# A change to a kernel

A Trainium2 kernel in raw Bass. Each change is traced through the code before it is run; then its result is given, and at the end why.

## The inputs

The reference program's inputs, by name, type and shape:

~~~text
x: float32 [50000, 160]
src: int32 [25000]
dst: int32 [25000]
edge_attr_10: float32 [25000, 10]
edge_attr_16: float32 [25000, 16]
edge_attr_4: float32 [25000, 4]
edge_attr_8: float32 [25000, 8]
node_vec1: float32 [50000, 1]
node_vec1_n2: float32 [50000, 1]
node_vec1_n3: float32 [50000, 1]
L0_gnn_W_sc_s: float32 [64, 64]
L0_gnn_W_sc_v: float32 [32, 32]
L0_gnn_W1_s: float32 [64, 64]
L0_gnn_W1_v: float32 [32, 32]
L0_gnn_W2_s: float32 [96, 64]
L0_gnn_W2_v: float32 [96, 32]
L0_gnn_W3: float32 [96, 1]
L0_gnn_fcW1: float32 [8, 64]
L0_gnn_fcW2: float32 [64, 192]
L1_gnn_W_si0: float32 [64, 64]
L1_gnn_W_si1: float32 [32, 32]
L1_gnn_W_l1_0: float32 [64, 64]
L1_gnn_W_l1_1: float32 [32, 32]
L1_gnn_W_l2_00: float32 [64, 64]
L1_gnn_W_l2_10: float32 [32, 64]
L1_gnn_W_l2_01: float32 [64, 32]
L1_gnn_W_l2_11: float32 [32, 32]
L1_gnn_W_fc1: float32 [10, 100]
L1_gnn_W_fc2: float32 [100, 192]
L2_gnn_Wfc1: float32 [16, 64]
L2_gnn_Wfc2: float32 [64, 192]
L2_gnn_Wsc0: float32 [64, 64]
L2_gnn_Wsc1: float32 [32, 32]
L2_gnn_Wl1_0: float32 [64, 64]
L2_gnn_Wl1_1: float32 [32, 32]
L2_gnn_Wl2_s: float32 [96, 64]
L2_gnn_Wl2_v: float32 [96, 32]
L2_gnn_Wa: float32 [96, 1]
L3_gnn_Ws_sc_a: float32 [64, 64]
L3_gnn_Wv_sc_a: float32 [32, 32]
L3_gnn_Ws_sc_c: float32 [64, 64]
L3_gnn_Wv_sc_c: float32 [32, 32]
L3_gnn_Ws_l1_a: float32 [64, 64]
L3_gnn_Wv_l1_a: float32 [32, 32]
L3_gnn_Ws_l1_c: float32 [64, 64]
L3_gnn_Wv_l1_c: float32 [32, 32]
L3_gnn_W_fc1: float32 [10, 100]
L3_gnn_W_fc2: float32 [100, 192]
L3_gnn_Ws_l2_a: float32 [96, 96]
L3_gnn_Wv_l2_a: float32 [96, 96]
L3_gnn_Ws_l2_c: float32 [96, 96]
L3_gnn_Wv_l2_c: float32 [96, 96]
L3_gnn_Ws_l3: float32 [96, 64]
L3_gnn_Wv_l3: float32 [96, 32]
~~~

## The kernel

This version passes the check below. Parts that the changes do not touch are left out, as marked.

~~~python
import numpy as np
import concourse.bass as bass
from concourse import mybir
from contextlib import ExitStack
N_NODES, N_EDGES = 50000, 25000
S, V = 64, 32
F = S + 3 * V
XW = F + 4
P = 128
BT = 4
NBLK = 100
NP = NBLK * BT * P
NPAIR = 98
NT = 2 * NPAIR
EP = NT * P
EA = 38
RING = 4
AW = 2 + F
AW3 = 2 * F
# ... lines 20 to 23 left out
C_S, C_X = float(np.sin(np.pi / 8.0)), float(np.cos(np.pi / 8.0))
EPS = 1e-5
# ... lines 26 to 31 stand in the diff
    dict(rad=8, at=4, hid=64, silu=True, hs=r(8), w=r(64), fs=r(64), fv=r(32), sc=r(64), scv=r(32),
         conv=r(10) * r(96), extra=0.1 * r(10) * r(96), groups=1),
    dict(rad=10, at=12, hid=100, silu=False, hs=r(10), w=float(np.sqrt(2.0)) * r(100), fs=r(64), fv=r(32),
         sc=r(64), scv=r(32), conv=0.5 * 0.25 * r(96), extra=1.0, groups=1),
# ... lines 36 to 48 left out
def back(k, turn, lag):
    return (k - lag) % RING, turn + (k - lag) // RING
def steps(eng, first, last, steady, body):
    lo, hi = steady
    for q in range(first, lo):
        body(q, q % RING, q // RING)
    with eng.Fori(0, (hi - lo) // RING) as i:
        for k in range(RING):
            body(i * RING + (lo + k), k, i + lo // RING)
    for q in range(hi, last):
        body(q, q % RING, q // RING)
def within(q, lo, hi):
    return lo <= q < hi if isinstance(q, int) else True
def wait(eng, sem, value):
    if isinstance(value, int) and value <= 0:
        return
    eng.wait_ge(sem, value)
def alone(eng, passed):
    eng.sem_inc(passed, 1)
def build(nc, nodes, pairs, eattr, w, out):
    f32, i32 = mybir.dt.float32, mybir.dt.int32
    ALU, ACT, AX = mybir.AluOpType, mybir.ActivationFunctionType, mybir.AxisListType
    ctx = ExitStack()
    with ctx:
        def sb(name, shape, dt=f32):
            return ctx.enter_context(nc.sbuf_tensor(name, shape, dt))
        def sem(name):
            return ctx.enter_context(nc.semaphore(name))
# ... lines 77 to 80 left out
        agg3 = nc.dram_tensor("aggregates_3", (NP, AW3), f32, kind="Internal").ap()
# ... lines 82 to 85 left out
        same_all = sb("same_all", [P, EP])
        meta_all = sb("meta_all", [P, NPAIR, 16])
# ... lines 88 to 101 stand in the diff
        sidx = sb("sidx", [P, RING, 2])
        xg = sb("xg", [P, RING, 2, XC])
        xT = sb("xT", [P, 2, 512])
# ... lines 105 to 107 left out
        msg = sb("msg", [P, 2, 2, 4, MR])
        dprod = sb("dprod", [P, 2, 3, 32])
# ... lines 110 to 129 stand in the diff
        pairs0 = part(0, 512).bitcast(i32)
        prev0 = part(512, 512).bitcast(i32)
# ... lines 132 to 151 left out
        sort_pair = arena[:, 7020:7022].bitcast(i32)
        sort_attr = arena[:, 7024:7024 + EA]
# ... lines 154 to 160 stand in the diff
        dcol_turned = sem("dcol_turned")
        copied, sort_dma, pos_ready, sort_io, sort_chain = (sem("copied"), sem("sort_dma"), sem("pos_ready"),
                                                            sem("sort_io"), sem("sort_chain"))
        ranks_free = sem("ranks_free")
        bcast_in, scattered, iota_ready = sem("bcast_in"), sem("scattered"), sem("iota_ready")
        records_ready = sem("records_ready")
        stage_zero, rows_in, attr_in0, stage_in = sem("stage_zero"), sem("rows_in"), sem("attr_in0"), sem("stage_in")
# ... lines 168 to 174 left out
        zeroed, zeroed3 = sem("zeroed"), sem("zeroed3")
        meta_in, ea_in, sidx_in = sems("meta_in", RING), sems("ea_in", RING), sems("sidx_in", RING)
        gathered, spread = sems("gathered", RING), sems("spread", RING)
        turned, turned_out = sem("turned"), sem("turned_out")
        h_ready, h_act, f_ready, w_ready = sem("h_ready"), sem("h_act"), sem("f_ready"), sem("w_ready")
        y_ready, wy_ready, dprod_ready, msg_ready = sem("y_ready"), sem("wy_ready"), sem("dprod_ready"), sem("msg_ready")
        fa_out, f_summed = sem("fa_out"), sem("f_summed")
# ... lines 182 to 194 stand in the diff
        EDGE_STEADY, POOL_STEADY = (4, 96), (8, 96)
        NODE_STEADY = (4, NBLK)
# ... lines 197 to 200 left out
        def node_count(l, b):
            return b + (l * NBLK + 1)
        def node_slot(l, turn):
            return turn + (l * (NBLK // RING) + 1)
        block = ctx.enter_context(nc.Block())
        N_ROWS_IN, N_STAGE = 5, 0
        def weight_loads():
            g = lambda n: w[n]
            loads = []
            for l, L in enumerate(LAYERS):
                names = [
# ... lines 212 to 220 left out
                    dict(fc1='L3_gnn_W_fc1', fc2='L3_gnn_W_fc2', s=['L3_gnn_Ws_l1_a', 'L3_gnn_Ws_l1_c'],
                         v=['L3_gnn_Wv_l1_a', 'L3_gnn_Wv_l1_c'], cs=['L3_gnn_Ws_sc_a', 'L3_gnn_Ws_sc_c'],
                         cv=['L3_gnn_Wv_sc_a', 'L3_gnn_Wv_sc_c'], l2s=None, l2v=None, ex=None),
                ][l]
                st = STAGE[l]
                loads.append((fc1[l][100:100 + L["rad"], :], g(names['fc1'])))
# ... lines 227 to 241 stand in the diff
                        row += g(n).shape[0]
                    row = 1
# ... lines 244 to 258 left out
            return loads
        STAGE, col = [], 0
# ... lines 261 to 267 stand in the diff
            STAGE.append(st)
        assert col <= 4096
        LOADS = weight_loads()
        flat = lambda ap: ap.rearrange("e c -> (e c)")
# ... lines 272 to 275 left out
        def _(sp):
# ... lines 277 to 302 left out
            for l in range(4):
                L = LAYERS[l]
                def edge_loads(q, k, turn):
                    if within(q, 0, NPAIR):
                        pair = (NPAIR - 1) - q
                        if not isinstance(q, int):
                            pair = sp.snap(pair)
                        ea = rec_attr.rearrange("(q t p) c -> p q t c", t=2, p=P)
                        wait(sp, msg_ready, edge_count(l, q - RING))
                        alone(sp, passed["sp"])
                        sp.dma_start(meta[:, k, :], meta_all[:, bass.ds(pair, 1), :]
                                     .rearrange("p o c -> p (o c)")).then_inc(meta_in[k], 16)
                        sp.dma_start(xg[:, k, :, XW:XW + L["rad"]],
                                     ea[:, bass.ds(pair, 1), :, L["at"]:L["at"] + L["rad"]]
                                     .rearrange("p o t c -> p (o t) c")).then_inc(ea_in[k], 16)
                    if within(q, 4, NPAIR + 4):
                        pair = (NPAIR + 3) - q
                        if not isinstance(q, int):
                            pair = sp.snap(pair)
                        if l or within(q, 8, NPAIR + 8):
                            kk, tt = back(k, turn, 8)
                            wait(sp, spread[kk], slot_count(l, kk, tt) * 32)
                            alone(sp, passed["sp"])
                        sp.dma_start(sidx[:, k, :], meta_all[:, bass.ds(pair, 1), 2:4]
# ... lines 327 to 337 stand in the diff
                for k in range(RING):
                    sp.wait_ge(spread[k], 32 * slot_uses[k] * (l + 1))
# ... lines 340 to 346 stand in the diff
                    sp.dma_start(abuf[:, k].rearrange("p t c -> p (t c)"),
                                 arows[bass.ds(b, 1)].rearrange("o p c -> (o p) c")).then_inc(a_in[k], 16)
# ... lines 349 to 356 stand in the diff
            gp.wait_ge(ident_a, 1)
            gp.affine_select(out=ident[:, :], in_=ident[:, :], compare_op=ALU.not_equal, fill=1.0, base=0,
                             pattern=[[-1, P]], channel_multiplier=1).then_inc(ident_ready, 1)
            gp.dma_start(rec_pairs.rearrange("(q e) c -> q (e c)", q=P), pairs.rearrange("(q e) c -> q (e c)", q=P)).then_inc(copied, 16)
# ... lines 361 to 385 left out
            for l in range(4):
                def edge_moves(q, k, turn):
# ... lines 388 to 394 left out
                    if within(q, 6, NPAIR + 6):
                        kk, tt = back(k, turn, 6)
                        gp.wait_ge(tot_out, edge_count(l, q - 6))
                        gp.wait_ge(sidx_in[kk], slot_count(l, kk, tt) * 16)
                        alone(gp, passed["gp"])
                        for t in range(2):
                            at = bass.IndirectOffsetOnAxis(ap=sidx[:, kk, t:t + 1].bitcast(i32), axis=0)
                            gp.indirect_dma_start(agg if l < 3 else agg3, at, tot[:, kk, t, 0:aw[l]], None,
                                                  bounds_check=NP - 1, oob_is_err=False).then_inc(spread[kk], 16)
# ... lines 404 to 473 stand in the diff
            pe.wait_ge(viol_ready, 1)
            nc.tensor.matmul(bank[0][0:1, 0:1], viol, ones[0:NPAIR, 0:1], start=True, stop=True).then_inc(viol_summed, 1)
# ... lines 476 to 504 left out
            for l in range(4):
# ... lines 506 to 510 left out
                def edge_products(q, k, turn):
# ... lines 512 to 562 left out
                        second_map(1)
# ... lines 564 to 575 stand in the diff
                            last = nc.tensor.matmul(bank[2][:, t * 192:(t + 1) * 192], hT[0:L["hid"], k2, t * P:(t + 1) * P],
# ... lines 577 to 582 left out
                pe.wait_ge(msg_ready, edge_count(l, NPAIR - 1))
# ... lines 584 to 614 stand in the diff
            act.wait_ge(meta_ready, 1)
            act.wait_ge(weights_ready, 1)
            for l in range(4):
                L = LAYERS[l]
                G = L["groups"]
                fb = [bank[3], bank[3]] if G == 1 else [bank[3], bank[4]]
# ... lines 621 to 668 left out
                def node_copies(b, k, turn):
                    if within(b, 0, NBLK):
                        base = b * 2 + 2 * l * NBLK
# ... lines 672 to 691 stand in the diff
            def link(ins):
                count[0] += 1
                ins.then_inc(chain, 1)
# ... lines 695 to 701 stand in the diff
            nc.vector.tensor_copy(dst0, pairs0.rearrange("q (e c) -> q e c", c=2)[:, :, 1])
# ... lines 703 to 706 left out
            nc.vector.tensor_scalar(flag, bank[0][0:1, 0:1], 0.5, None, ALU.is_gt).then_inc(flag_ready, 1)
# ... lines 708 to 778 left out
            dve.engine_nop().then_inc(meta_ready, 1)
            dve.wait_ge(stage_in, 16 * len(LOADS))
            scaled = lambda to, of, c: nc.vector.tensor_scalar(to, of, float(c), None, ALU.mult)
            for l, L in enumerate(LAYERS):
                st, hid, G = STAGE[l], L["hid"], L["groups"]
                scaled(fc2[l][:, 0:160], stage[0:hid, st['fc2']:st['fc2'] + 160], L["w"])
# ... lines 785 to 795 stand in the diff
                        scaled(w2[l][:, t, 0:1], stage[0:MR, o:o + 1], L["extra"])
# ... lines 797 to 817 left out
            for l in range(4):
                L = LAYERS[l]
                G = L["groups"]
                def edge_vectors(q, k, turn):
# ... lines 822 to 849 left out
                    else:
                        dve.wait_ge(fa_out, q + 1)
                        for t in range(2):
                            last = nc.vector.scalar_tensor_tensor(out=fsum[:, k2, t, :], in0=bank[3 + t][:, F:2 * F],
# ... lines 854 to 866 left out
                    dve.wait_ge(dprod_ready, edge_count(l, q))
# ... lines 868 to 944 stand in the diff
    a = {n: np.asarray(v) for n, v in inputs.items()}
    rows = lambda n, fill=0: np.full((n, 1), fill)
# ... lines 947 to 950 left out
    pairs = np.stack([np.concatenate([a["src"], np.zeros(pad, np.int32)]),
                      np.concatenate([a["dst"], np.full(pad, N_NODES, np.int32)])], axis=1)
# ... lines 953 to 963 left out
~~~

## The check

Each version is built for the chip and then run in the instruction-level simulator with its race detector on. The run must end, and the outputs must be finite and agree with the reference within bounds. A version can fail by a data race, a semaphore race, a deadlock, NaN or inf, wrong values, a read of memory that it has not written, or a refusal by the build. The simulator fills memory that was never written with NaN and refuses most reads of bytes that still belong to an earlier tile.

## Change 1, to the kernel above

~~~diff
--- before.py
+++ after.py
@@ -26,6 +26,7 @@
 SORT_COLS = 784
 TWO_PI_HI = 6.28125
 TWO_PI_LO = float(2 * np.pi - 6.28125)
+GUESS = float(0x5f3759df)
 ROUND = 12582912.0
 r = lambda n: float(1.0 / np.sqrt(float(n)))
 LAYERS = [
@@ -88,14 +89,16 @@
         dst_col = sb("dst_col", [P, NPAIR, 2])
         ident = sb("ident", [P, P])
         ones = sb("ones", [P, 1])
-        eps = sb("eps", [P, 1])
+        half_pi = sb("half_pi", [P, 1])
         zeros = sb("zeros", [P, 2025])
         fc1 = [sb(f"fc1_{l}", [P, L["hid"]]) for l, L in enumerate(LAYERS)]
         fc2 = [sb(f"fc2_{l}", [L["hid"], 192]) for l, L in enumerate(LAYERS)]
         w1s = [sb(f"w1s_{l}", [S, L["groups"] * S]) for l, L in enumerate(LAYERS)]
         w1v = [sb(f"w1v_{l}", [96, L["groups"] * 96]) for l, L in enumerate(LAYERS)]
-        scs = [sb(f"scs_{l}", [S, L["groups"] * S]) for l, L in enumerate(LAYERS)]
-        scv = [sb(f"scv_{l}", [96, L["groups"] * 96]) for l, L in enumerate(LAYERS)]
+        sc_head = [sb(f"sc_head_{l}", [P, F]) for l in range(3)]
+        sc_tail = [sb(f"sc_tail_{l}", [P, 96]) for l in range(3)]
+        scs3 = sb("scs_3", [S, 2 * S])
+        scv3 = sb("scv_3", [96, 2 * 96])
         aw = [AW, AW, AW, AW3]
         w2 = [sb(f"w2_{l}", [MR, 2, aw[l]]) for l in range(4)]
         meta = sb("meta", [P, RING, 16])
@@ -110,20 +113,22 @@
         fsum = sb("fsum", [P, 2, 2, F])
         aggT = sb("aggT", [MR, 2, 512])
         tot = sb("tot", [P, RING, 2, AW3])
-        arena = sb("arena", [P, RING * BT * (XW + AW + F)])
+        arena = sb("arena", [P, RING * BT * (XW + AW + XW)])
         o1 = RING * BT * XW
         o2 = o1 + RING * BT * AW
         xn = arena[:, 0:o1].rearrange("p (r t c) -> p r t c", r=RING, t=BT)
         an = arena[:, o1:o2].rearrange("p (r t c) -> p r t c", r=RING, t=BT)
-        yn = arena[:, o2:o2 + RING * BT * F].rearrange("p (r t c) -> p r t c", r=RING, t=BT)
+        yn = arena[:, o2:o2 + RING * BT * XW].rearrange("p (r t c) -> p r t c", r=RING, t=BT)
         an3 = same_all[:, 0:RING * BT * AW3].rearrange("p (r t c) -> p r t c", r=RING, t=BT)
         stats = sb("stats", [P, 2, BT, 6])
         mv = sb("mv", [P, RING, BT, 2])
-        std = sb("std", [P, RING, BT])
+        var = sb("var", [P, 2, BT])
+        newton = sb("newton", [P, 2, 3, BT])
         rstd = sb("rstd", [P, RING, BT])
         shift = sb("shift", [P, RING, BT])
         gates = sb("gates", [P, RING, BT, 2])
-        trig = sb("trig", [P, RING, 6, 2, BT])
+        trig = sb("trig", [P, RING, 6, BT])
+        waves = sb("waves", [P, RING, 2, BT])
         inv_count = sb("inv_count", [P, RING, 2, BT])
         def part(a, n, rows=NPAIR):
             return arena[0:rows, a:a + n]
@@ -154,7 +159,7 @@
         attr_rows = same_all[0:NPAIR, 4096:4096 + 256 * EA]
         stage = same_all[:, 0:4096]
         bank = [ctx.enter_context(nc.psum_tensor(f"bank{i}", [P, 512], f32)) for i in range(8)]
-        passed = {e: sem(f"passed_{e}") for e in ("sp", "gp", "pe", "dve")}
+        passed = {e: sem(f"passed_{e}") for e in ("sp", "gp", "pe", "dve", "act")}
         filled = sem("filled")
         given_in, given_seen = sem("given_in"), sem("given_seen")
         viol_ready, viol_summed, flag_ready = sem("viol_ready"), sem("viol_summed"), sem("flag_ready")
@@ -182,13 +187,15 @@
         carried_tot = sem("carried_tot")
         summed, summed_out = sems("summed", 2), sems("summed_out", 2)
         tot_ready, carried, tot_out = sems("tot_ready", 2), sems("carried", 2), sem("tot_out")
-        y_half, y_part, count_max = sem("y_half"), sem("y_part"), sem("count_max")
-        TRIG_OPS = 12
+        y_part, count_max = sem("y_part"), sem("count_max")
+        TRIG_OPS = 8
         PC2 = TRIG_OPS * NBLK
+        ROOT_OPS = 11
         x_in, a_in, stored = sems("x_in", RING), sems("a_in", RING), sems("stored", RING)
         nturned, nturned_out, sc_ready = sem("nturned"), sem("nturned_out"), sem("sc_ready")
+        abs_ready, gated, pair_summed, attr_copied = sem("abs_ready"), sem("gated"), sem("pair_summed"), sem("attr_copied")
         y_stt, y_sum, stats_ready, mv_ready = sem("y_stt"), sem("y_sum"), sem("stats_ready"), sem("mv_ready")
-        std_ready, rstd_ready, shift_ready, normed = sem("std_ready"), sem("rstd_ready"), sem("shift_ready"), sem("normed")
+        root_chain, shift_ready, normed = sem("root_chain"), sem("shift_ready"), sem("normed")
         gates_ready, trig_ready, sin_ready, count_ready, pool_chain = (sem("gates_ready"), sem("trig_ready"),
                                                                        sem("sin_ready"), sem("count_ready"), sem("pool_chain"))
         slot_uses = [len(range(k, NPAIR, RING)) for k in range(RING)]
@@ -227,15 +234,23 @@
                 o, f = st['fc2'], g(names['fc2'])
                 for at, a, b in ((0, 0, 64), (64, 128, 160), (96, 64, 128), (160, 160, 192)):
                     loads.append((stage[0:L["hid"], o + at:o + at + b - a], f[:, a:b]))
-                for key, name in (('w1s', 's'), ('scs', 'cs')):
+                for key, name in (('w1s', 's'), ('scs', 'cs'))[0:1 if l < 3 else 2]:
                     for j, n in enumerate(names[name]):
                         loads.append((stage[0:S, st[key] + j * S:st[key] + (j + 1) * S], g(n)))
-                for key, name in (('w1v', 'v'), ('scv', 'cv')):
+                for key, name in (('w1v', 'v'), ('scv', 'cv'))[0:1 if l < 3 else 2]:
                     for j, n in enumerate(names[name]):
                         for d in range(3):
                             c = st[key] + j * 96 + d * V
                             loads.append((stage[d:d + 3 * (V - 1) + 1:3, c:c + V], g(n)))
                 if l < 3:
+                    loads.append((stage[0:S, st['head']:st['head'] + S], g(names['cs'][0])))
+                    for d in range(3):
+                        of = g(names['cv'][0])
+                        cut = -(-(64 - d) // 3)
+                        c, row = st['head'] + S + d * V, S + d
+                        loads.append((stage[row:row + 3 * (cut - 1) + 1:3, c:c + V], of[0:cut, :]))
+                        c, row = st['tail'] + d * V, 96 + 3 * cut + d - 64
+                        loads.append((stage[row:row + 3 * (V - cut - 1) + 1:3, c:c + V], of[cut:V, :]))
                     o, row = st['w2'], 1
                     for n in names['l2s']:
                         loads.append((stage[row:row + g(n).shape[0], o + 2:o + 2 + S], g(n)))
@@ -261,7 +276,8 @@
         for l, L in enumerate(LAYERS):
             st = {}
             for key, width in (('fc2', 192), ('w1s', L["groups"] * S), ('w1v', L["groups"] * 96),
-                               ('scs', L["groups"] * S), ('scv', L["groups"] * 96),
+                               ('scs' if l == 3 else 'head', 2 * S if l == 3 else F),
+                               ('scv' if l == 3 else 'tail', 2 * 96 if l == 3 else 96),
                                ('w2', AW) if l < 3 else ('l2', 480 + 4 * MR)):
                 st[key] = col
                 col += width
@@ -327,11 +343,13 @@
                                      .rearrange("p o c -> p (o c)")).then_inc(sidx_in[k], 16)
                 if l == 0:
                     sp.wait_ge(meta_ready, 1)
-                steps(sp, 0, NPAIR + 4, POOL_STEADY, edge_loads)
-                if l == 0:
-                    z3 = flat(agg3).rearrange("(c p n) -> c p n", p=P, n=2000)
-                    for c in range(NP * AW3 // (P * 2000)):
-                        sp.dma_start(z3[c], zeros[:, 0:2000]).then_inc(zeroed3, 16)
+                z3 = flat(agg3).rearrange("(c p n) -> c p n", c=NBLK, p=P)
+                def edge_loads_and_zeros(q, k, turn):
+                    edge_loads(q, k, turn)
+                    if l == 1 and within(q, 0, NBLK):
+                        c = q if isinstance(q, int) else sp.snap(q)
+                        sp.dma_start(z3[bass.ds(c, 1)].rearrange("o p n -> (o p) n"), zeros[:, 0:BT * AW3]).then_inc(zeroed3, 16)
+                steps(sp, 0, NPAIR + 4, POOL_STEADY, edge_loads_and_zeros)
                 xrows = xtab[l].rearrange("(b p t) c -> b p (t c)", p=P, t=BT)
                 arows = (agg if l < 3 else agg3).rearrange("(b p t) c -> b p (t c)", p=P, t=BT)
                 abuf = an if l < 3 else an3
@@ -340,7 +358,9 @@
                 def node_loads(b, k, turn):
                     if not isinstance(b, int):
                         b = sp.snap(b)
-                    wait(sp, stored[k], node_slot(l, turn - 1) * 16)
+                    wait(sp, y_sum, node_count(l, b - RING))
+                    if l < 3 or isinstance(b, int) and b < RING:
+                        wait(sp, attr_copied, node_count(l, b - RING))
                     alone(sp, passed["sp"])
                     sp.dma_start(xn[:, k].rearrange("p t c -> p (t c)"),
                                  xrows[bass.ds(b, 1)].rearrange("o p c -> (o p) c")).then_inc(x_in[k], 16)
@@ -349,8 +369,7 @@
                 steps(sp, 0, NBLK, NODE_STEADY, node_loads)
             for k in range(RING):
                 sp.wait_ge(stored[k], 16 * 4 * (NBLK // RING))
-            for c in (zeroed3,):
-                sp.wait_ge(c, 16 * (NP * AW3 // (P * 2000)))
+            sp.wait_ge(zeroed3, 16 * NBLK)
         @block.gpsimd
         def _(gp):
             gp.memset(ident[:, :], 0.0).then_inc(ident_a, 1)
@@ -404,70 +423,70 @@
                 if l == 0:
                     gp.wait_ge(zeroed, 16 * (NP * AW // (P * 2025)))
                 if l == 3:
-                    gp.wait_ge(zeroed3, 16 * (NP * AW3 // (P * 2000)))
+                    gp.wait_ge(zeroed3, 16 * NBLK)
                 for k in range(RING):
                     wait(gp, stored[k], l * (NBLK // RING) * 16)
                 steps(gp, 0, NPAIR + 6, POOL_STEADY, edge_moves)
+                G = LAYERS[l]["groups"]
                 to = out if l == 3 else xtab[l + 1]
                 xrows = to.rearrange("(b p t) c -> b p t c", p=P, t=BT)
                 def node_moves(b, k, turn):
-                    if within(b, 0, NBLK):
-                        gp.wait_ge(x_in[k], node_slot(l, turn) * 16)
+                    if within(b, 3, NBLK + 3):
+                        kk, tt = back(k, turn, 3)
+                        done = b - 3
+                        if not isinstance(b, int):
+                            done = gp.snap(done)
+                        gp.wait_ge(normed, node_count(l, b - 3))
+                        if l < 3:
+                            gp.wait_ge(attr_copied, node_count(l, b - 3))
+                        width = F if l == 3 else XW
+                        gp.dma_start(xrows[bass.ds(done, 1)].rearrange("o p t c -> (o p) t c"),
+                                     yn[:, kk, :, 0:width]).then_inc(stored[kk], 16)
+                    if not within(b, 0, NBLK):
+                        return
+                    gp.wait_ge(x_in[k], node_slot(l, turn) * 16)
+                    x0 = xn[:, k, :, F]
+                    def link(ins, at):
+                        ins.then_inc(pool_chain, 1)
+                        gp.wait_ge(pool_chain, at)
+                        alone(gp, passed["gp"])
+                    if l < 3:
+                        wait(gp, stored[k], node_slot(l, turn - 1) * 16)
+                        alone(gp, passed["gp"])
+                        gp.tensor_copy(yn[:, k, :, F:XW], xn[:, k, :, F:XW]).then_inc(attr_copied, 1)
+                    if l != 1:
+                        wait(gp, y_sum, node_count(l, b - RING))
                         gp.wait_ge(a_in[k], node_slot(l, turn) * 16)
-                        x0 = xn[:, k, :, F]
-                        base = lambda n: (l * NBLK + b) * n if isinstance(b, int) else b * n + l * NBLK * n
-                        if l == 2:
-                            gp.wait_ge(count_ready, b + 1)
-                            wait(gp, y_sum, node_count(l, b - RING))
-                            gp.tensor_tensor(gates[:, k, :, 0], x0, inv_count[:, k, 1, :], ALU.mult).then_inc(pool_chain, 1)
-                            gp.wait_ge(pool_chain, PC2 + b * 3 + 1)
-                            alone(gp, passed["gp"])
-                            gp.tensor_tensor(gates[:, k, :, 1], gates[:, k, :, 0], gates[:, k, :, 0], ALU.mult).then_inc(pool_chain, 1)
-                            gp.wait_ge(pool_chain, PC2 + b * 3 + 2)
-                            alone(gp, passed["gp"])
-                            gp.tensor_tensor(gates[:, k, :, 0], gates[:, k, :, 1], an[:, k, :, 0], ALU.mult).then_inc(pool_chain, 1)
-                            gp.wait_ge(pool_chain, PC2 + b * 3 + 3)
-                            alone(gp, passed["gp"])
-                            gp.engine_nop().then_inc(gates_ready, 1)
-                        if l == 3:
-                            wait(gp, y_sum, node_count(l, b - RING))
-                            gp.tensor_tensor(gates[:, k, :, 0], x0, xn[:, k, :, F + 2], ALU.mult)
-                            gp.tensor_tensor(gates[:, k, :, 1], xn[:, k, :, F + 1], xn[:, k, :, F + 2], ALU.mult).then_inc(gates_ready, 1)
-                        if l == 0:
-                            T = trig[:, k]
-                            n = [0]
-                            def link(ins):
-                                ins.then_inc(pool_chain, 1)
-                                n[0] += 1
-                                gp.wait_ge(pool_chain, b * TRIG_OPS + n[0])
-                                alone(gp, passed["gp"])
-                            wait(gp, y_sum, node_count(l, b - RING))
-                            link(gp.tensor_tensor(T[:, 0, 0, :], an[:, k, :, 0], x0, ALU.mult))
-                            link(gp.tensor_copy(T[:, 0, 1, :], T[:, 0, 0, :]))
-                            link(gp.tensor_scalar(T[:, 1, 0, :], T[:, 0, 0, :], float(0.5 / np.pi), None, ALU.mult))
-                            link(gp.tensor_scalar(T[:, 1, 1, :], T[:, 1, 0, :], 0.25, None, ALU.add))
-                            link(gp.tensor_scalar(T[:, 2], T[:, 1], ROUND, None, ALU.add))
-                            link(gp.tensor_scalar(T[:, 1], T[:, 2], ROUND, None, ALU.subtract))
-                            link(gp.tensor_scalar(T[:, 2], T[:, 1], TWO_PI_HI, None, ALU.mult))
-                            link(gp.tensor_tensor(T[:, 3], T[:, 0], T[:, 2], ALU.subtract))
-                            link(gp.tensor_scalar(T[:, 2], T[:, 1], TWO_PI_LO, None, ALU.mult))
-                            link(gp.tensor_tensor(T[:, 4], T[:, 3], T[:, 2], ALU.subtract))
-                            link(gp.tensor_scalar(T[:, 4, 1, :], T[:, 4, 1, :], float(np.pi / 2), None, ALU.add))
-                            link(gp.tensor_scalar(T[:, 3], T[:, 4], 3.1415925, -3.1415925, ALU.min, ALU.max))
-                            gp.engine_nop().then_inc(trig_ready, 1)
-                            gp.wait_ge(sin_ready, b + 1)
-                            gp.tensor_tensor(gates[:, k, :, 0], T[:, 5, 0, :], x0, ALU.mult)
-                            gp.tensor_tensor(gates[:, k, :, 1], T[:, 5, 1, :], x0, ALU.mult).then_inc(gates_ready, 1)
-                    if within(b, 2, NBLK + 2):
-                        kk, tt = back(k, turn, 2)
-                        b2 = b - 2
-                        if not isinstance(b, int):
-                            b2 = gp.snap(b2)
-                        gp.wait_ge(normed, node_count(l, b - 2))
-                        width = F if l == 3 else XW
-                        gp.dma_start(xrows[bass.ds(b2, 1)].rearrange("o p t c -> (o p) t c"),
-                                     xn[:, kk, :, 0:width]).then_inc(stored[kk], 16)
-                steps(gp, 0, NBLK + 2, NODE_STEADY, node_moves)
+                        alone(gp, passed["gp"])
+                    if l == 0:
+                        angle, turns, rounded, less, rest, clipped = (trig[:, k, n] for n in range(6))
+                        at = b * TRIG_OPS
+                        link(gp.tensor_tensor(angle, an[:, k, :, 0], x0, ALU.mult), at + 1)
+                        link(gp.tensor_scalar(turns, angle, float(0.5 / np.pi), ROUND, ALU.mult, ALU.add), at + 2)
+                        link(gp.tensor_scalar(rounded, turns, ROUND, None, ALU.subtract), at + 3)
+                        link(gp.tensor_scalar(turns, rounded, TWO_PI_HI, None, ALU.mult), at + 4)
+                        link(gp.tensor_tensor(less, angle, turns, ALU.subtract), at + 5)
+                        link(gp.tensor_scalar(turns, rounded, TWO_PI_LO, None, ALU.mult), at + 6)
+                        link(gp.tensor_tensor(rest, less, turns, ALU.subtract), at + 7)
+                        link(gp.tensor_scalar(clipped, rest, 3.1415925, -3.1415925, ALU.min, ALU.max), at + 8)
+                        gp.engine_nop().then_inc(trig_ready, 1)
+                        gp.wait_ge(sin_ready, b + 1)
+                        gp.tensor_tensor(gates[:, k, :, 0], waves[:, k, 0, :], x0, ALU.mult)
+                        gp.tensor_tensor(gates[:, k, :, 1], waves[:, k, 1, :], x0, ALU.mult).then_inc(gates_ready, 1)
+                    if l == 2:
+                        gp.wait_ge(count_ready, b + 1)
+                        alone(gp, passed["gp"])
+                        at = b * 2 + PC2
+                        link(gp.tensor_tensor(gates[:, k, :, 0], x0, inv_count[:, k, 1, :], ALU.mult), at + 1)
+                        link(gp.tensor_tensor(gates[:, k, :, 1], gates[:, k, :, 0], gates[:, k, :, 0], ALU.mult), at + 2)
+                        gp.tensor_tensor(gates[:, k, :, 0], gates[:, k, :, 1], an[:, k, :, 0], ALU.mult).then_inc(gates_ready, 1)
+                    if l == 3:
+                        gp.tensor_tensor(gates[:, k, :, 0], x0, xn[:, k, :, F + 2], ALU.mult)
+                        gp.tensor_tensor(gates[:, k, :, 1], xn[:, k, :, F + 1], xn[:, k, :, F + 2], ALU.mult).then_inc(gates_ready, 1)
+                        gp.wait_ge(gated, node_count(l, b))
+                        alone(gp, passed["gp"])
+                        gp.tensor_tensor(an3[:, k, :, 0:F], an3[:, k, :, 0:F], an3[:, k, :, F:2 * F], ALU.add).then_inc(pair_summed, 1)
+                steps(gp, 0, NBLK + 3, NODE_STEADY, node_moves)
         @block.tensor
         def _(pe):
             pe.wait_ge(ident_ready, 1)
@@ -564,12 +583,12 @@
                     if has_new:
                         wait(pe, msg_ready, edge_count(l, q - 1))
                         for t in range(2):
-                            for g in range(G):
-                                o = fo[t] + g * F
-                                nc.tensor.matmul(fb[t][:, o:o + S], xT[0:S, k2, t * P:(t + 1) * P],
-                                                 w1s[l][:, g * S:(g + 1) * S], start=True, stop=True)
-                                last = nc.tensor.matmul(fb[t][:, o + S:o + F], xT[0:96, k2, (2 + t) * P:(3 + t) * P],
-                                                        w1v[l][:, g * 96:(g + 1) * 96], start=True, stop=True)
+                            both = lambda ap: ap.rearrange("p (g c) -> p g c", g=G)
+                            to = both(fb[t][:, fo[t]:fo[t] + G * F])
+                            nc.tensor.matmul(to[:, :, 0:S], xT[0:S, k2, t * P:(t + 1) * P], both(w1s[l][:, :]),
+                                             start=True, stop=True)
+                            last = nc.tensor.matmul(to[:, :, S:F], xT[0:96, k2, (2 + t) * P:(3 + t) * P],
+                                                    both(w1v[l][:, :]), start=True, stop=True)
                         last.then_inc(f_ready, 1)
                         pe.wait_ge(h_act, edge_count(l, q))
                         for t in range(2):
@@ -584,31 +603,42 @@
                 if l == 3:
                     pe.wait_ge(carried_tot, edge_count(l, NPAIR - 1))
                 def node_products(b, k, turn):
-                    pe.wait_ge(x_in[k], node_slot(l, turn) * 16)
                     base = b * 2 + 2 * l * NBLK
+                    kk, tt = back(k, turn, 1)
+                    has_new, has_old = within(b, 0, NBLK), within(b, 1, NBLK + 1)
+                    if has_new:
+                        pe.wait_ge(x_in[k], node_slot(l, turn) * 16)
                     for d in range(2):
-                        wait(pe, nturned_out, base + (d - 1))
-                        for c, a in ((0, 0), (1, S)):
-                            for t in range(2):
-                                last = nc.tensor.transpose(bank[d][0:96, (2 * c + t) * P:(2 * c + t + 1) * P],
-                                                           xn[:, k, 2 * d + t, a:a + 96], ident[:, :])
-                        last.then_inc(nturned, 1)
-                    for d in range(2):
-                        pe.wait_ge(nturned_out, base + (d + 1))
+                        if has_new:
+                            wait(pe, nturned_out, base + (d - 1))
+                            alone(pe, passed["pe"])
+                            rows = P if G == 1 else 96
+                            for c, a in ((0, 0), (1, F - rows)):
+                                for t in range(2):
+                                    last = nc.tensor.transpose(bank[d][0:rows, (2 * c + t) * P:(2 * c + t + 1) * P],
+                                                               xn[:, k, 2 * d + t, a:a + rows], ident[:, :])
+                            last.then_inc(nturned, 1)
+                        if not has_old:
+                            continue
+                        pe.wait_ge(nturned_out, base + (d - 1))
                         if G == 1:
+                            wait(pe, y_stt, base + (d - 5))
+                        else:
                             wait(pe, y_stt, base + (d - 3))
-                        else:
-                            wait(pe, y_stt, base + (d - 1))
                         for t in range(2):
-                            for g in range(G):
-                                ob = bank[2 + 2 * (k % 2) + d] if G == 1 else bank[2 + 2 * d + t]
-                                o = t * F if G == 1 else g * F
-                                nc.tensor.matmul(ob[:, o:o + S], xT[0:S, d, t * P:(t + 1) * P],
-                                                 scs[l][:, g * S:(g + 1) * S], start=True, stop=True)
-                                last = nc.tensor.matmul(ob[:, o + S:o + F], xT[0:96, d, (2 + t) * P:(3 + t) * P],
-                                                        scv[l][:, g * 96:(g + 1) * 96], start=True, stop=True)
+                            ob = bank[2 + 2 * (kk % 2) + d] if G == 1 else bank[2 + 2 * d + t]
+                            head, tail = xT[:, d, t * P:(t + 1) * P], xT[:, d, (2 + t) * P:(3 + t) * P]
+                            if G == 1:
+                                nc.tensor.matmul(ob[:, t * F:(t + 1) * F], head, sc_head[l][:, :], start=True, stop=False)
+                                last = nc.tensor.matmul(ob[:, t * F + S:(t + 1) * F], tail[96:P, :], sc_tail[l][96:P, :],
+                                                        start=False, stop=True)
+                            else:
+                                both = lambda ap: ap.rearrange("p (g c) -> p g c", g=G)
+                                to = both(ob[:, 0:G * F])
+                                nc.tensor.matmul(to[:, :, 0:S], head[0:S, :], both(scs3[:, :]), start=True, stop=True)
+                                last = nc.tensor.matmul(to[:, :, S:F], tail[0:96, :], both(scv3[:, :]), start=True, stop=True)
                         last.then_inc(sc_ready, 1)
-                steps(pe, 0, NBLK, NODE_STEADY, node_products)
+                steps(pe, 0, NBLK + 1, NODE_STEADY, node_products)
                 pe.wait_ge(y_stt, 2 * NBLK * (l + 1))
         @block.scalar
         def _(act):
@@ -672,20 +702,37 @@
                         for d in range(2):
                             act.wait_ge(nturned, base + (d + 1))
                             wait(act, sc_ready, base + (d - 1))
-                            nc.scalar.activation(xT[0:96, d, :], bank[d][0:96, :], ACT.Copy).then_inc(nturned_out, 1)
+                            rows = P if G == 1 else 96
+                            nc.scalar.activation(xT[0:rows, d, :], bank[d][0:rows, :], ACT.Copy).then_inc(nturned_out, 1)
                         if l == 0:
                             act.wait_ge(trig_ready, b + 1)
-                            nc.scalar.activation(trig[:, k, 5], trig[:, k, 3], ACT.Sin).then_inc(sin_ready, 1)
-                    if within(b, 1, NBLK + 1):
-                        kk, tt = back(k, turn, 1)
-                        act.wait_ge(mv_ready, node_count(l, b - 1))
-                        nc.scalar.activation(std[:, kk, :], mv[:, kk, :, 1], ACT.Sqrt, bias=eps[:, :]).then_inc(std_ready, 1)
-                        act.wait_ge(shift_ready, node_count(l, b - 1))
+                            wait(act, gates_ready, b + (1 - RING))
+                            nc.scalar.activation(trig[:, k, 0], trig[:, k, 5], ACT.Abs).then_inc(abs_ready, 1)
+                            nc.scalar.activation(waves[:, k, 0, :], trig[:, k, 5], ACT.Sin)
+                            act.wait_ge(abs_ready, b + 1)
+                            nc.scalar.activation(waves[:, k, 1, :], trig[:, k, 0], ACT.Sin, scale=-1.0,
+                                                 bias=half_pi[:, :]).then_inc(sin_ready, 1)
+                    if within(b, 2, NBLK + 2):
+                        kk, tt = back(k, turn, 2)
+                        act.wait_ge(shift_ready, node_count(l, b - 2))
                         for t in range(BT):
-                            last = nc.scalar.activation(xn[:, kk, t, 0:F], yn[:, kk, t, :], ACT.Identity,
+                            last = nc.scalar.activation(yn[:, kk, t, 0:F], yn[:, kk, t, 0:F], ACT.Identity,
                                                         bias=shift[:, kk, t:t + 1], scale=rstd[:, kk, t:t + 1])
                         last.then_inc(normed, 1)
-                steps(act, 0, NBLK + 1, NODE_STEADY, node_copies)
+                    if within(b, 0, NBLK):
+                        if l == 1:
+                            act.wait_ge(x_in[k], node_slot(l, turn) * 16)
+                            act.wait_ge(a_in[k], node_slot(l, turn) * 16)
+                        else:
+                            act.wait_ge(gates_ready, b + {0: 1, 2: NBLK + 1, 3: 2 * NBLK + 1}[l])
+                        alone(act, passed["act"])
+                        for g in range(G):
+                            for j in range(BT):
+                                gate = xn[:, k, j, F:F + 1] if l == 1 else gates[:, k, j, g:g + 1]
+                                sums = an[:, k, j, 2:AW] if G == 1 else an3[:, k, j, g * F:(g + 1) * F]
+                                last = nc.scalar.activation(sums, sums, ACT.Copy, scale=gate)
+                        last.then_inc(gated, 1)
+                steps(act, 0, NBLK + 2, NODE_STEADY, node_copies)
         @block.vector
         def _(dve):
             count = [0]
@@ -695,7 +742,7 @@
                 dve.wait_ge(chain, count[0])
             nc.vector.memset(prev0, -1)
             nc.vector.memset(ones[:, :], 1.0)
-            nc.vector.memset(eps[:, :], EPS)
+            nc.vector.memset(half_pi[:, :], float(np.pi / 2))
             link(nc.vector.memset(zeros[:, :], 0.0))
             dve.engine_nop().then_inc(filled, 1)
             dve.wait_ge(given_in, 48)
@@ -785,11 +832,16 @@
                 scaled(fc2[l][:, 160:192], stage[0:hid, st['fc2'] + 160:st['fc2'] + 192], L["w"] * R3)
                 scaled(w1s[l][:, :], stage[0:S, st['w1s']:st['w1s'] + G * S], L["fs"])
                 scaled(w1v[l][:, :], stage[0:96, st['w1v']:st['w1v'] + G * 96], L["fv"])
-                scaled(scs[l][:, :], stage[0:S, st['scs']:st['scs'] + G * S], L["sc"])
-                for g in range(G):
-                    of = stage[0:96, st['scv'] + g * 96:st['scv'] + (g + 1) * 96]
-                    scaled(scv[l][:, g * 96:(g + 1) * 96].rearrange("p (v d) -> p v d", d=3),
-                           of.rearrange("p (d v) -> p v d", d=3), L["scv"])
+                mixed = lambda to, of: scaled(to.rearrange("p (v d) -> p v d", d=3),
+                                              of.rearrange("p (d v) -> p v d", d=3), L["scv"])
+                if l < 3:
+                    scaled(sc_head[l][:, 0:S], stage[:, st['head']:st['head'] + S], L["sc"])
+                    mixed(sc_head[l][:, S:F], stage[:, st['head'] + S:st['head'] + F])
+                    mixed(sc_tail[l][96:P, :], stage[96:P, st['tail']:st['tail'] + 96])
+                else:
+                    scaled(scs3[:, :], stage[0:S, st['scs']:st['scs'] + G * S], L["sc"])
+                    for g in range(G):
+                        mixed(scv3[:, g * 96:(g + 1) * 96], stage[0:96, st['scv'] + g * 96:st['scv'] + (g + 1) * 96])
                 if l < 3:
                     for t in range(2):
                         o = st['w2']
@@ -868,77 +920,90 @@
                     nc.vector.tensor_reduce(msg[:, k2, :, 0, 1 + S:97], dprod[:, :, :, :].rearrange("p t d v -> p t v d"),
                                             AX.X, ALU.add).then_inc(msg_ready, 1)
                 steps(dve, 0, NPAIR + 2, EDGE_STEADY, edge_vectors)
-                abuf = an if l < 3 else an3
                 def node_vectors(b, k, turn):
                     k2 = k % 2
                     base = b * 2 + 2 * l * NBLK
-                    def finish():
-                        kk, tt = back(k, turn, 1)
-                        dve.wait_ge(std_ready, node_count(l, b - 1))
-                        nc.vector.reciprocal(rstd[:, kk, :], std[:, kk, :]).then_inc(rstd_ready, 1)
-                        dve.wait_ge(rstd_ready, node_count(l, b - 1))
-                        nc.vector.scalar_tensor_tensor(out=shift[:, kk, :], in0=mv[:, kk, :, 0], scalar=-1.0,
-                                                       in1=rstd[:, kk, :], op0=ALU.mult, op1=ALU.mult).then_inc(shift_ready, 1)
-                    if not within(b, 0, NBLK):
-                        return finish()
-                    dve.wait_ge(x_in[k], node_slot(l, turn) * 16)
-                    if l == 2:
+                    kk, tt = back(k, turn, 1)
+                    v, (y, a, c) = var[:, kk % 2], (newton[:, kk % 2, n] for n in range(3))
+                    R = rstd[:, kk, :]
+                    stt = nc.vector.scalar_tensor_tensor
+                    ops = [lambda: nc.vector.tensor_scalar(v, mv[:, kk, :, 1], EPS, None, ALU.add),
+                           lambda: nc.vector.tensor_scalar(y.bitcast(i32), v.bitcast(i32), -0.5, GUESS, ALU.mult, ALU.add)]
+                    for n in range(3):
+                        ops += [lambda: stt(out=a, in0=y, scalar=-0.5, in1=v, op0=ALU.mult, op1=ALU.mult),
+                                lambda: nc.vector.tensor_tensor(c, a, y, ALU.mult),
+                                lambda to=y if n < 2 else R: stt(out=to, in0=c, scalar=1.5, in1=y, op0=ALU.add, op1=ALU.mult)]
+                    ops.append(lambda: stt(out=shift[:, kk, :], in0=mv[:, kk, :, 0], scalar=-1.0, in1=R,
+                                           op0=ALU.mult, op1=ALU.mult))
+                    done = [0]
+                    rooted = within(b, 1, NBLK + 1)
+                    def root(n=1):
+                        for _ in range(n):
+                            i = done[0]
+                            if not rooted or i > ROOT_OPS:
+                                return
+                            if i == 0:
+                                dve.wait_ge(mv_ready, node_count(l, b - 1))
+                                wait(dve, normed, node_count(l, b - 1 - RING))
+                            else:
+                                dve.wait_ge(root_chain, (b + (l * NBLK - 1)) * ROOT_OPS + i)
+                            alone(dve, passed["dve"])
+                            ops[i]().then_inc(root_chain if i < ROOT_OPS else shift_ready, 1)
+                            done[0] += 1
+                    def inverse_count(b, k, turn):
                         dve.wait_ge(a_in[k], node_slot(l, turn) * 16)
-                        wait(dve, gates_ready, b + (NBLK + 1 - RING))
                         nc.vector.tensor_scalar(inv_count[:, k, 0, :], an[:, k, :, 1], 1.0, None, ALU.max).then_inc(count_max, 1)
+                        root()
                         dve.wait_ge(count_max, b + 1)
                         nc.vector.reciprocal(inv_count[:, k, 1, :], inv_count[:, k, 0, :]).then_inc(count_ready, 1)
-                    if l == 0:
-                        dve.wait_ge(gates_ready, b + 1)
-                    wait(dve, normed, node_count(l, b - RING))
-                    for d in range(2):
-                        dve.wait_ge(sc_ready, base + (d + 1))
-                        for t in range(2):
-                            j = 2 * d + t
-                            g = gates[:, k, j, 1:2] if l == 0 else xn[:, k, j, F:F + 1]
-                            ob = bank[2 + 2 * (k % 2) + d][:, t * F:(t + 1) * F] if G == 1 else bank[2 + j][:, 0:F]
-                            last = nc.vector.scalar_tensor_tensor(out=yn[:, k, j, :], in0=ob, scalar=g,
-                                                                  in1=xn[:, k, j, 0:F], op0=ALU.mult, op1=ALU.add)
+                    if within(b, 0, NBLK):
+                        if l == 2 and isinstance(b, int) and b == 0:
+                            inverse_count(b, k, turn)
+                        if l == 2 and within(b, 0, NBLK - 1):
+                            inverse_count(b + 1, (k + 1) % RING, turn + (k + 1) // RING)
+                        root()
+                        dve.wait_ge(x_in[k], node_slot(l, turn) * 16)
+                        if l == 0:
+                            dve.wait_ge(gates_ready, b + 1)
+                        wait(dve, stored[k], node_slot(l, turn - 1) * 16)
+                        alone(dve, passed["dve"])
+                        for d in range(2):
+                            dve.wait_ge(sc_ready, base + (d + 1))
+                            for g in range(G):
+                                for t in range(2):
+                                    j = 2 * d + t
+                                    gate = gates[:, k, j, 1:2] if l == 0 else xn[:, k, j, F + g:F + g + 1]
+                                    ob = bank[2 + 2 * (k % 2) + d][:, t * F:(t + 1) * F] if G == 1 else \
+                                        bank[2 + j][:, g * F:(g + 1) * F]
+                                    last = stt(out=yn[:, k, j, 0:F], in0=ob, scalar=gate,
+                                               in1=(xn if g == 0 else yn)[:, k, j, 0:F], op0=ALU.mult, op1=ALU.add)
+                                    if t == 1:
+                                        last.then_inc(y_stt if g == G - 1 else y_part, 1)
+                                    root()
+                                if g < G - 1:
+                                    dve.wait_ge(y_part, b * 2 + (d + 1))
                         if G == 1:
-                            last.then_inc(y_stt, 1)
+                            dve.wait_ge(gated, node_count(l, b))
                         else:
-                            last.then_inc(y_half, 1)
-                            dve.wait_ge(y_half, b * 2 + (d + 1))
-                            for t in range(2):
-                                j = 2 * d + t
-                                last = nc.vector.scalar_tensor_tensor(out=yn[:, k, j, :], in0=bank[2 + j][:, F:2 * F],
-                                                                      scalar=xn[:, k, j, F + 1:F + 2], in1=yn[:, k, j, :],
-                                                                      op0=ALU.mult, op1=ALU.add)
-                            last.then_inc(y_stt, 1)
-                        if d == 0 and within(b, 1, NBLK):
-                            finish()
-                    dve.wait_ge(a_in[k], node_slot(l, turn) * 16)
-                    if l == 2:
-                        dve.wait_ge(gates_ready, b + (NBLK + 1))
-                    if l == 3:
-                        dve.wait_ge(gates_ready, b + (2 * NBLK + 1))
-                    dve.wait_ge(y_stt, base + 2)
-                    for g in range(G):
+                            dve.wait_ge(pair_summed, b + 1)
+                        dve.wait_ge(y_stt, base + 2)
+                        gated_sums = an[:, k, :, 2:AW] if G == 1 else an3[:, k, :, 0:F]
+                        nc.vector.tensor_tensor(yn[:, k, :, 0:F], yn[:, k, :, 0:F], gated_sums, ALU.add).then_inc(y_sum, 1)
+                        root()
+                        dve.wait_ge(y_sum, node_count(l, b))
                         for j in range(BT):
-                            gate = xn[:, k, j, F:F + 1] if l == 1 else gates[:, k, j, g:g + 1]
-                            a = abuf[:, k, j, 2:AW] if G == 1 else abuf[:, k, j, g * F:(g + 1) * F]
-                            last = nc.vector.scalar_tensor_tensor(out=yn[:, k, j, :], in0=a, scalar=gate, in1=yn[:, k, j, :],
-                                                                  op0=ALU.mult, op1=ALU.add)
-                        if g < G - 1:
-                            last.then_inc(y_part, 1)
-                            dve.wait_ge(y_part, b + 1)
-                    last.then_inc(y_sum, 1)
-                    dve.wait_ge(y_sum, node_count(l, b))
-                    for j in range(BT):
-                        last = nc.vector.bn_stats(stats[:, k2, j, :], yn[:, k, j, :])
-                    last.then_inc(stats_ready, 1)
-                    dve.wait_ge(stats_ready, node_count(l, b))
-                    alone(dve, passed["dve"])
-                    for j in range(BT):
-                        last = nc.vector.bn_aggr(mv[:, k, j, :], stats[:, k2, j, :])
-                    last.then_inc(mv_ready, 1)
-                steps(dve, 0, NBLK + 1, NODE_STEADY, node_vectors)
-_INTS = ["pairs"]
+                            last = nc.vector.bn_stats(stats[:, k2, j, :], yn[:, k, j, 0:F])
+                            if j == BT - 1:
+                                last.then_inc(stats_ready, 1)
+                            root()
+                    root(ROOT_OPS + 1)
+                    if within(b, 0, NBLK):
+                        dve.wait_ge(stats_ready, node_count(l, b))
+                        alone(dve, passed["dve"])
+                        for j in range(BT):
+                            last = nc.vector.bn_aggr(mv[:, k, j, :], stats[:, k2, j, :])
+                        last.then_inc(mv_ready, 1)
+                steps(dve, 0, NBLK + 1, NODE_STEADY if l != 2 else (4, NBLK - 4), node_vectors)
 def kernel(**inputs):
     import concourse.bacc as bacc
     from concourse.bass_utils import run_bass_kernel_spmd
~~~

### Trace

1. Hunks in order.
- GUESS is added. eps becomes half_pi. scs/scv become sc_head, sc_tail, scs3, scv3.
- Arena gives yn width XW. std and the doubled trig go; var, newton, waves arrive.
- Semaphores: y_half, std_ready, rstd_ready out; abs_ready, gated, pair_summed, attr_copied, root_chain, passed_act in.
- Weight loads and STAGE gain head/tail.
- agg3 zeroing moves into SP's layer 1 edge loop.
- SP node loads wait on y_sum/attr_copied instead of stored.
- gpsimd: new trig, attribute copy, stores from yn at lag 3, pair sum.
- PE: grouped matmuls; node products lag one block.
- ACT: Abs/Sin, in-place normalisation, gating.
- DVE: Newton root, one y_sum add, inverse_count one block ahead.

2. Space. The arena grows 16*4 floats, 256 B; sc_head adds 3*384 = 1152 B; trig shrinks. Growth is small. Stage columns: l<3 takes 192+64+96+160+96+162 = 770, times 3 = 2310. Layer 3 takes 192+128+192+128+192 = 832, plus 480+4*MR. `msg[..., 1 + S:97]` suggests MR is at least 97 (its definition is left out); with MR = 98 that is 872 and a total of 4014, under `assert col <= 4096`.

3. Head/tail rows. Vector component i = 3v+d sits in x column 64+i. Head is x columns 0..127. d=0: cut 22, rows 64..127; d=1: cut 21, rows 65..125; d=2: cut 21, rows 66..126. Tail is columns 32..159, so row r holds i = r-32. d=0: row 96+66-64 = 98, i = 66 = 3*22. d=1: row 96, i = 64 = 3*21+1. d=2: row 97, i = 65. Counts 10, 11, 11 end at rows 125, 126, 127. Every row 96..127 is covered once. The rest of head must be zero. Is it? stage_zero exists but its memset line is left out, so its row extent cannot be checked.

4. Head matmul writes `t*F:(t+1)*F` with start=True; tail adds to the last 96 columns with start=False, and those bits were just set. The t=1 start clears the bank's bits after t=0 is complete, harmless. K=32 at partition 96 on both operands is a row tile the Trainium skill allows (0/32/64/96). The skill warns of two row tiles of one tiling mode in one bank; a 128-row matmul covers all four row groups, so this pair is not two disjoint tiles. Some risk remains here.

5. Grouped matmuls: output `to[:, :, 0:S]` with G=2 is 2x64 columns, rhs `both(w1s)` is 2x64; 320 columns fit in one bank. Nothing accumulates across.

6. PE order, l=0, b=5. base=10. Transposes d=0 need nturned_out ≥ 9, which is block 4 d=0 copied. Product (4,0) needs the same 9; product (4,1) needs 10. Bank for block 4 is 2+d, last used by block 2, whose y_stt is 5+d = base+(d-5). With G=2 the previous user is block 3, count 7+d = base+(d-3). ACT copy (5,d) waits sc_ready ≥ 9+d, so xT is free. b=100 runs only has_old. These close.

7. SP node loads no longer wait on stored. Could layer l+1 read xtab[l+1] before it lands? gpsimd waits `stored[k]` at l*25*16 before scattering, and SP waits `spread[k]` at 32*slot_uses*(l+1) before its node loads. Closed transitively. For overwriting xn/an: y_sum(b-4) follows gated, y_stt and (l=3) pair_summed. The gpsimd copy is covered by attr_copied; at l=3, b=3 it asks 300, exactly the total.

8. yn reuse: DVE and gpsimd (l<3) both wait `stored[k]` at node_slot(l, turn-1)*16. gpsimd issues the store of b-4 in iteration b-1, before asking for it at b. In l=3 gpsimd writes no yn. The store waits normed and attr_copied. Columns F:XW are written by the copy before every XW-wide store.

9. Circular wait? gpsimd b needs normed(b-3), given by ACT b-1. ACT b needs trig_ready(b) from gpsimd b, then shift_ready(b-2) from DVE b-1. DVE b-1 needs gated(b-1), ACT b-1, and sc_ready(b-1), PE b. PE b needs x_in(b), which needs y_sum(b-4), and nturned_out(b-1). In l=3 gpsimd b waits gated(b), whose ACT chain needs DVE b-1 and hence pair_summed(b-1), earlier. In l=2 DVE at b waits a_in(b+1), needing y_sum(b-3) and attr_copied(b-3), both earlier. No cycle.

10. Trig: 8 links match TRIG_OPS; turns are rounded via ROUND, each link waits its count. clipped is trig 5. ACT writes Abs to trig 0 after trig_ready, waits abs_ready, then sin(pi/2-|x|), which is cosine. half_pi is memset before `filled` and meta_ready. waves[k] is overwritten after gates_ready b-3, block b-4 consumed. gates[k] is rewritten after y_sum(b-4).
Layer 2 chain: PC2 = 800, two links per block, `b * 2 + PC2`. count_ready increments once per block. inverse_count rewrites a slot only after gated(b-3) was waited.

11. Root: ops are 2+9+1 = 12, indices 0..11. Eleven increments of root_chain, then shift_ready. For l=1, b=5: (5+99)*11+i, prior blocks 104, agrees. Does the last flush run? `root(ROOT_OPS + 1)` also runs at b=100. Index 0 waits mv_ready(b-1) and normed(b-5), protecting rstd and shift. mv[kk] is rewritten four blocks later. The int32 view times -0.5 plus GUESS stays below 2^31; conversion loses low bits only. An initial error near 3% shrinks below 1e-6 by three Newton steps. `to=y if n < 2 else R` binds per loop, so R gets the third.

12. DVE steady for l=2 is (4,96), 23 trips; 96..98 run as ints with inverse_count(b+1), 99 skips it. y_part increments once per d in l=3, waited as b*2+(d+1). gates_ready offsets 1, 101, 201 match layers 0, 2, 3.

13. ACT gating: `ACT.Copy, scale=gate` takes a [P,1] pointer, which the skill allows as a per-partition scale. Columns 2:AW are written while gpsimd reads column 0 and DVE column 1, disjoint. In l=1 ACT waits x_in and a_in itself; elsewhere gpsimd waited a_in before gates_ready. The next load on each semaphore follows y_sum, hence every waiter.

14. agg3 zeroing: 51200*320/100/128 = 1280 = BT*AW3, within zeros' 2025. q = 0..99 gives 100 DMAs, 1600 counts; gpsimd at l=3 and SP's end wait 16*NBLK. Only totals are waited on, so no intermediate count can mislead.

15. Weighing: no printed line yields a race, cycle or wrong index. The riskiest new access is SP overwriting xn/an without the stored wait, closed by `wait(sp, y_sum, ...)` with attr_copied, and for DRAM by the spread wait. Remaining doubt lies in the unseen stage memset and the matmul at partition 96. The forecast is that the version passes.

Verdict before the run: it passes the check (chance of passing: 80 in 100).

### Result

The version passed the check.

## Why change 1 passed

A near version failed with a data race:

~~~text
RaceCondition: Single-core race (core 0)
WRITE(arena) without proper synchronization with prior op READ(arena) which is Pool instruction #2096, but this WRITE is only synchronized with Pool instructions through #1700. The current op is SDMA packets on HWDGE queue of SP (qSPDynamicHW) engines 0,1,2,3,4,5,6,7,8,9,10,11,12,13,14,15 (#1035 on engine 0).
Prior Instruction I-2607 :  PL TensorCopy out=[dt.float32@arena_set+5376:[[7840, 128], [164, 4], [1, 4]]] in=[dt.float32@arena_set+160:[[7840, 128], [164, 4], [1, 4]]]  update:S[attr_copied]++1
[cut]
~~~

From that version to this one:

~~~diff
--- before.py
+++ after.py
@@ -360,4 +360,6 @@
                         b = sp.snap(b)
                     wait(sp, y_sum, node_count(l, b - RING))
+                    if l < 3 or isinstance(b, int) and b < RING:
+                        wait(sp, attr_copied, node_count(l, b - RING))
                     alone(sp, passed["sp"])
                     sp.dma_start(xn[:, k].rearrange("p t c -> p (t c)"),
@@ -436,4 +438,6 @@
                             done = gp.snap(done)
                         gp.wait_ge(normed, node_count(l, b - 3))
+                        if l < 3:
+                            gp.wait_ge(attr_copied, node_count(l, b - 3))
                         width = F if l == 3 else XW
                         gp.dma_start(xrows[bass.ds(done, 1)].rearrange("o p t c -> (o p) t c"),
~~~

The easiest place to break is SP's reload of an `xn` slot. It used to follow `stored[k]`. Now it follows `y_sum`, while a new Pool instruction, `gp.tensor_copy(yn[:, k, :, F:XW], xn[:, k, :, F:XW])`, also reads that slot.

In layer 1 nothing behind `y_sum` passes through that copy. ACT takes its gate straight from `xn` after its own `x_in` and `a_in` waits, and none of DVE's waits needs the same block's copy: its `stored[k]` wait asks only for the slot's previous turn. A finished sum therefore says nothing about Pool. The line that holds is `wait(sp, attr_copied, node_count(l, b - RING))`. Its guard `isinstance(b, int) and b < RING` carries it into layer 3, where blocks 0 to 3 overwrite slots that layer 2 copied: counts 297 to 300, the last being the total.

The near version lacked this wait, and also the `attr_copied` wait before Pool's own store, which the message does not concern. The message names the pair: an SP-queue DMA writing `arena`, and the earlier Pool TensorCopy reading at offset 160 and writing at 5376. Offset 160 is `xn` slot 0 column F; 5376 is 5216 + 160, `yn` slot 0 column F. The write was ordered only after Pool #1700, not #2096. The layer is not printed; layer 1 is likely.

The deciding rule comes from the message and the code: the overwriting DMA must be ordered after every reader, on each engine.

The trace in hindsight. The forecast was right. Step 7 decided it, with "The gpsimd copy is covered by attr_copied" and the recounted 300; step 15 named the same access.
Step 2 is false in "sc_head adds 3*384 = 1152 B": `sc_head` has 160 columns, 640 B a layer, replacing scs and scv of equal total width; the 1152 B are `sc_tail`'s, 96 columns in three layers.
Step 13 is false in "The next load on each semaphore follows y_sum, hence every waiter": in layer 1 Pool waits `x_in` for its copy outside the `y_sum` chain, and only `attr_copied` covers it.
Step 3 rested on the unseen stage memset; the pass settles that for the simulator. Step 2 guessed MR. Step 4's doubt about differing row tiles in one bank stays open for the chip, not run.

To carry over. When a buffer's reload wait is moved from the final store to an earlier completion, list every reader in each layer variant, including a newly added copy on another engine, and check that the new wait passes through it or that the reload also waits on its own semaphore.
